# A change to a kernel

A Trainium2 kernel in raw Bass. Each change is traced through the code before it is run; then its result is given, and at the end why.

## The inputs

From the reference program:

~~~python
kernel_name = 'mk_decoder_preln_d2_seqx_r8_d2a8e2'
~~~

The reference program's inputs, by name, type and shape:

~~~text
x: float32 [16, 128, 128]
ctx_512: float32 [16, 120, 64]
L0_attn_W_in: float32 [128, 512]
L0_attn_W_delta: float32 [256, 256]
L0_attn_b_delta: float32 [256]
L0_attn_W_B: float32 [256, 16]
L0_attn_W_C: float32 [256, 16]
L0_attn_A_log: float32 [256, 16]
L0_attn_D_param: float32 [256]
L0_attn_W_out: float32 [256, 128]
L0_xattn_Wq: float32 [128, 128]
L0_xattn_bq: float32 [128]
L0_xattn_Wk: float32 [64, 128]
L0_xattn_bk: float32 [128]
L0_xattn_Wv: float32 [64, 128]
L0_xattn_bv: float32 [128]
L0_ffn_w_router: float32 [128, 8]
L0_ffn_w1: float32 [8, 128, 256]
L0_ffn_w3: float32 [8, 128, 256]
L0_ffn_w2: float32 [8, 256, 128]
L0_ffn_sw1: float32 [128, 256]
L0_ffn_sw3: float32 [128, 256]
L0_ffn_sw2: float32 [256, 128]
L1_attn_omega: float32 [1, 1, 256]
L1_attn_Win: float32 [512, 128]
L1_attn_Wl: float32 [256, 256]
L1_attn_bl: float32 [256]
L1_attn_Wv: float32 [256, 256]
L1_attn_bv: float32 [256]
L1_attn_Wout: float32 [128, 256]
L1_xattn_Wq: float32 [128, 128]
L1_xattn_bq: float32 [128]
L1_xattn_Wk: float32 [64, 128]
L1_xattn_bk: float32 [128]
L1_xattn_Wv: float32 [64, 128]
L1_xattn_bv: float32 [128]
L1_xattn_Wo: float32 [128, 128]
L1_xattn_bo: float32 [128]
L1_ffn_gate_wi: float32 [128, 512]
L1_ffn_gate_bi: float32 [512]
L1_ffn_gate_wo: float32 [512, 128]
L1_ffn_gate_bo: float32 [128]
L1_ffn_exp_wi: float32 [8, 128, 512]
L1_ffn_exp_bi: float32 [8, 512]
L1_ffn_exp_wo: float32 [8, 512, 128]
L1_ffn_exp_bo: float32 [8, 128]
~~~

## The kernel

This version passes the check below. Parts that the changes do not touch are left out, as marked.

~~~python
import numpy as np
import concourse.bass as bass
from concourse import mybir
from contextlib import ExitStack
F32 = mybir.dt.float32
BF16 = mybir.dt.bfloat16
F32R = mybir.dt.float32r
ALU = mybir.AluOpType
ACT = mybir.ActivationFunctionType
AX = mybir.AxisListType
P = 128
B, T, D = 16, 128, 128
N = B * T
GB = 4
NG = B // GB
GT = GB * T
DI = 256
HI = DI // P
NS = 16
LK, DC = 120, 64
E = 8
H0 = 256
# ... lines 23 to 25 left out
NH, DK = 16, 8
HQ = 4
EPS = 1e-5
SELU_L = 1.0507009873554805
SELU_A = 1.6732632423543772
SELU_LA = SELU_L * SELU_A
NLN = 6
C4 = 4
NC = T // C4
KG = GB * NC
SPAN = 8
NSPAN = NC // SPAN
DRIVE = 4
NDRIVE = NC // DRIVE
FIRST_ROUND = (10, 18, 26)
POOL_HC = (1, 4, 7, 10, 13)
EB = 8
def decoder_program(nc, a, out):
    with ExitStack() as ctx:
        def sb(name, shape, dt=F32):
            return ctx.enter_context(nc.sbuf_tensor(name, shape, dt))
        def sem(name):
            return ctx.enter_context(nc.semaphore(name))
        ps = ctx.enter_context(nc.psum_tensor("ps", [P, 8, GT], F32))
        X = sb("X", [P, B, D])
        LN = sb("LN", [P, 2, N])
# ... lines 52 to 68 left out
        small = sb("small", [P, 4, B])
        coef = sb("coef", [P, 4, HI])
        ebs = sb("ebs", [P, E + 1, M1])
        nones = diagD[:, 0, :]
        rvv = sb("rvv", [P, NG, C4])
        w = {}
        for name, shape in (
# ... lines 76 to 78 left out
            ("router0", [P, E]),
            ("omega", [P, HI]), ("Win1", [P, 4, P]), ("Wl", [P, HI, DI]), ("bl", [P, HI]), ("Wv", [P, HI, DI]),
            ("bv", [P, HI]), ("Wout1", [P, HI, D]),
            ("Wq1", [P, P]), ("bq1", [P, 1]), ("Wk1", [DC + 1, P]), ("Wv1", [DC + 1, P]), ("Wo1", [P, P]),
# ... lines 83 to 88 left out
        with nc.sbuf_tensor("R", [P, 4, 2, 2 * GT], F32) as R:
# ... lines 90 to 93 left out
        with nc.sbuf_tensor("G", [P, 6, HI, N], F32) as G:
# ... lines 95 to 99 left out
        S = {}
        for name in (
            "x_in0", "x_in1", "x_in2", "x_in3", "w_mamba", "w_ctx", "w_lru", "w_att", "w_gate", "w_e0a", "w_e0b", "w_e1a", "w_e1b", "out_sent",
            "const", "const_rest", "dve_step", "act_step", "pool_step",
            "ln_stats", "ln_scale", "ln_xn_a", "ln_xn_b", "ln_tr", "ln_xnT", "ln_lo", "w_upper", "w_split",
# ... lines 105 to 114 left out
            "gu_mm", "g_act", "g_hid", "gl_mm", "gl_read", "gl_cw", "wt_mm", "wt_ev", "eb_mm", "eb_res",
            "up1_mm", "act1", "hid1", "down1", "res1", "coef_done", "coef_sp", "omega_ln",
        ):
            S[name] = sem(name)
        class Chain:
            def __init__(self, eng, s):
                self.eng, self.s, self.n = eng, s, 0
            def __call__(self, ins):
                self.n += 1
                ins.then_inc(self.s, 1)
                self.eng.wait_ge(self.s, self.n)
# ... lines 126 to 129 left out
        def wait_hc(eng, i):
            if on_pool(i):
                eng.wait_ge(S["hc_pool"], n_pool(i))
            else:
                eng.wait_ge(S["hc"], n_dve(i))
        SPLIT = (0, 2, 3, 5)
        PARTS = ((0, 0), (0, 1), (1, 0))
# ... lines 137 to 141 left out
        GBUF = lambda i: G[:, i, :, :]
# ... lines 143 to 160 left out
        cwT = G[0:E, 5, 1, :].rearrange("p (b t) -> p b t", b=B)
        xi, z1, lam, vv, nb, ww = (GBUF(i) for i in range(6))
        wc = xi
        parts = lambda buf: buf.rearrange("p h (i g k) -> p h i g k", i=C4, g=NG)
        pos = lambda buf, g: parts(buf)[:, :, :, g, :]
        row = lambda buf, g: buf.rearrange("p (i g k) -> p i g k", i=C4, g=NG)[:, :, g, :]
        mix = lambda ap: ap.rearrange("p (i k) -> p i k", i=C4)
        sq = LN[:, 0, :].rearrange("p (j h i k) -> p j h i k", j=2, h=HI, i=C4)
        s_sb = LN[:, 0, :]
# ... lines 170 to 187 left out
        def h_span(i):
            first = i % 2 * HI * KG
            return ps[:, 2 + i // 2, first:first + HI * KG].rearrange("p (h g k) -> p h g k", h=HI, g=NG)
        def y_out(g, h):
            if h == 0:
                return r0[:, gcols(g)]
            return (R[:, 2, 0, :] if g < 2 else R[:, 3, 1, :])[:, g % 2 * GT:(g % 2 + 1) * GT]
# ... lines 195 to 211 left out
        def bank(i, n=1):
            return ps[:, i:i + n, :]
        by_position = lambda ap: ap.rearrange("p (b c i) -> p i c b", b=GB, i=C4)
        @block.sync
        def _(sp):
            for g in range(NG):
                sp.dma_start(X[:, gb(g), :], a["x"].rearrange("b t d -> t b d")[:, gb(g), :]).then_inc(S[f"x_in{g}"], 16)
            half = lambda ap: ap.rearrange("(k p) n -> p k n", p=P)
            row = lambda ap: ap.rearrange("(o n) -> o n", o=1)
            tiles = lambda ap: ap.rearrange("p (m n) -> p m n", n=P)
            def load(s, pairs):
                for name, src in pairs:
                    sp.dma_start(w[name][:], src).then_inc(S[s], 16)
# ... lines 225 to 227 left out
            load("w_ctx", (("ctxT", a["ctxT"]), ("Wq0", a["Wq0"]), ("bq0", a["bq0"]), ("Wk0", a["Wk0"]),
                           ("Wv0", a["Wv0"]), ("router0", a["router0"])))
            load("w_lru", (("Win1", tiles(a["Win1"])), ("Wl", half(a["Wl"])), ("bl", a["bl"]),
                           ("Wv", half(a["Wv"])), ("bv", a["bv"]), ("Wout1", half(a["Wout1"]))))
            load("w_att", (("Wq1", a["Wq1"]), ("bq1", a["bq1"]), ("Wk1", a["Wk1"]), ("Wv1", a["Wv1"]),
                           ("Wo1", a["Wo1"]), ("bo1", row(a["bo1"]))))
            load("w_gate", (("gate_wi", tiles(a["gate_wi"])), ("gate_bi", a["gate_bi"]),
                            ("gate_wo", half(a["gate_wo"])), ("gate_bo", row(a["gate_bo"])),
                            ("exp_bi", a["exp_bi"]), ("exp_bo", a["exp_bo"])))
            def expert0(slot, s, w1, w3, w2):
                sp.dma_start(ew0[:, slot, 0, :], w1).then_inc(S[s], 16)
                sp.dma_start(ew0[:, slot, 1, :], w3).then_inc(S[s], 16)
                sp.dma_start(ew0[:, slot, 2, :].rearrange("p (m n) -> p m n", m=M0), half(w2)).then_inc(S[s], 16)
# ... lines 241 to 248 left out
            def expert1(slot, s, e):
                sp.dma_start(ew1[:, slot, 0, :], a["exp_wi"][e]).then_inc(S[s], 16)
                sp.dma_start(ew1[:, slot, 1, :].rearrange("p (m n) -> p m n", m=M1), half(a["exp_wo"][e])).then_inc(S[s], 16)
# ... lines 252 to 261 left out
        def _(pool):
            step = Chain(pool, S["pool_step"])
            gp = nc.gpsimd
            def ln_scale(i, groups=range(NG)):
                for g in groups:
                    pool.wait_ge(S["ln_stats"], i * NG + g + 1)
                    step(gp.tensor_tensor(rstd[:, gb(g)], small[:, 0, gb(g)], mhalf[:, gb(g)], ALU.pow))
                    gp.tensor_tensor(shift[:, gb(g)], nmean[:, gb(g)], rstd[:, gb(g)], ALU.mult).then_inc(S["ln_scale"], 1)
            def split(n, src):
                step(gp.tensor_copy(whl[:, wslot(n), 0], src))
                gp.tensor_tensor(whl[:, wslot(n), 1], src, whl[:, wslot(n), 0].bitcast(F32), ALU.subtract).then_inc(S["w_split"], 1)
# ... lines 273 to 293 left out
            def drive(i):
                if i % NS == 0:
                    pool.wait_ge(S["dl_done"], 2 * (i // NS) + 2)
                pool.wait_ge(S["b_copied"], i + 1)
                if i >= 3:
                    pool.wait_ge(S["scanned"], i - 2)
                gp.tensor_tensor(halves(dBu[i % 3]), duT[:, :, gcols(i // NS)],
                                 Bsb[:, i % 4:i % 4 + 1, :].broadcast_to([P, HI, GT]), ALU.mult).then_inc(S["drive"], 1)
            def pool_hc(i):
                k = n_pool(i) - 1
                pool.wait_ge(S["scanned"], i + 1)
                pool.wait_ge(S["c_copied"], k + 1)
                if i >= 3:
                    pool.wait_ge(S["y_acc"], i - 2)
                gp.tensor_tensor(halves(hC[i % 3]), halves(hst[i % 3]),
                                 Csb[:, k % 2:k % 2 + 1, :].broadcast_to([P, HI, GT]), ALU.mult).then_inc(S["hc_pool"], 1)
# ... lines 310 to 318 left out
            def split_e0(e):
                pool.wait_ge(S["w_e0b" if e % 2 else "w_e0a"], 48 * (e // 2 + 1))
                if e >= 2:
                    pool.wait_ge(S["up_mm"], M0 * NG * (e - 1))
                split(N_E0 + e, ew0[:, e % 2, 0:2].rearrange("p w n -> p (w n)"))
# ... lines 324 to 326 left out
            for e in range(2, E + 1):
                split_e0(e)
            pool.wait_ge(S["w_lru"], 16 * 6)
            pool.wait_ge(S["up_mm"], M0 * NG * E)
            split(N_WIN1, w["Win1"][:].rearrange("p m n -> p (m n)"))
            ln_scale(3)
            pool.wait_ge(S["xz_ev"], 1)
            for g in range(NG):
                L, V, W, C = (pos(buf, g) for buf in (lam, vv, ww, wc))
# ... lines 336 to 360 left out
            def drive_of(q):
                pool.wait_ge(S["s_copied"], DRIVE * (q + 1))
                d, n = (buf.rearrange("p h (q k) -> p h q k", k=KG)[:, :, :, drive_cols(q)] for buf in (ww, nb))
                sk = s_sb.rearrange("p (q k) -> p q k", k=KG)[:, :, drive_cols(q)]
                step(gp.tensor_tensor(d, d, sk.unsqueeze(1).broadcast_to([P, HI, C4 * NG, GB * DRIVE]), ALU.mult))
                gp.tensor_tensor(d, d, n, ALU.add).then_inc(S["drive1"], 1)
            def gate(r, features):
                pool.wait_ge(S["h_ev"], 2 * (r + 1))
                pool.wait_ge(S["z_silu"], HI)
                for h in features:
                    for g in range(NG):
                        ins = gp.tensor_tensor(in_time(y_out(g, h), r), by_chunk(row(z1[:, h], g), r), by_chunk(row(vv[:, h], g), r), ALU.mult)
                ins.then_inc(S["gated"], 1)
            pool.wait_ge(S["u_done"], 3 * NG)
# ... lines 375 to 388 left out
            def keys(b):
                if b >= 2:
                    pool.wait_ge(S["hs_mm"], 2 * (b - 1))
                for i in range(2):
                    ins = gp.tensor_tensor(kz[:, b % 2, i, :].rearrange("p (j k) -> p j k", j=HQ),
                                           khl[:, i, b, :].unsqueeze(1).broadcast_to([P, HQ, LK]),
                                           hmask[:].unsqueeze(2).broadcast_to([P, HQ, LK]), ALU.mult)
                ins.then_inc(S["kz_ready"], 1)
# ... lines 397 to 415 left out
            def split_e1(e):
                pool.wait_ge(S["w_e1b" if e % 2 else "w_e1a"], 32 * (e // 2 + 1))
                if e >= 2:
                    pool.wait_ge(S["up1_mm"], M1 * NG * (e - 1))
                elif e == 1:
                    pool.wait_ge(S["gu_mm"], M1 * NG)
                split(N_E1 + e, ew1[:, e % 2, 0])
# ... lines 423 to 426 left out
        def _(act):
            sc = nc.scalar
            step = Chain(act, S["act_step"])
            def normalize(i, g):
                act.wait_ge(S["ln_scale"], i * NG + g + 1)
                for b in range(g * GB, g * GB + GB // 2):
                    ins = sc.activation(xn[:, b, :], X[:, b, :], ACT.Identity, scale=rstd[:, b:b + 1], bias=shift[:, b:b + 1])
                ins.then_inc(S["ln_xn_a"], 1)
            def copy_xnT(i, g):
                act.wait_ge(S["ln_tr"], i * NG + g + 1)
                src = bank(ln_bank(i, g))[:, 0, :]
                if i == 2:
                    sc.copy(xnT[:, gcols(g)], src)
                if i == 3:
                    sc.copy(row(xhl[:, 0], g).rearrange("p i (c b) -> p i c b", b=GB), by_position(src)).then_inc(S["ln_xnT"], 1)
                else:
                    sc.copy((xhl[:, 0] if i in SPLIT else xnT)[:, gcols(g)], src).then_inc(S["ln_xnT"], 1)
            def layer_norm(i):
                for g in range(NG + 1):
                    if g < NG:
                        normalize(i, g)
                    if g:
                        copy_xnT(i, g - 1)
# ... lines 450 to 463 left out
            for g in range(NG):
                for m in range(HI):
                    act.wait_ge(S["dl_mm"], HI * g + m + 1)
                    sc.activation(tmpT[:, m, gcols(g)], bank(2 * (g % 2) + m)[:, 0, :], ACT.Abs,
                                  bias=w["b_delta"][:, m:m + 1]).then_inc(S["dl_abs"], 1)
                act.wait_ge(S["dl_abs"], HI * (g + 1))
                sc.activation(tmpT[:, :, gcols(g)], tmpT[:, :, gcols(g)], ACT.Exp, scale=-1.0).then_inc(S["dl_exp"], 1)
            step(sc.activation(negA[:].rearrange("p h n -> p (h n)"), w["A_log"][:].rearrange("p h n -> p (h n)"), ACT.Exp))
            step(sc.mul(negA[:].rearrange("p h n -> p (h n)"), negA[:].rearrange("p h n -> p (h n)"), -1.0))
            step(sc.activation(coef[:, 1, :], w["omega"][:], ACT.Abs))
            step(sc.activation(coef[:, 1, :], coef[:, 1, :], ACT.Exp, scale=-1.0))
            sc.activation(coef[:, 1, :], coef[:, 1, :], ACT.Ln, bias=1.0).then_inc(S["omega_ln"], 1)
            for g in range(NG):
                act.wait_ge(S["dl_exp"], g + 1)
                sc.activation(tmpT[:, :, gcols(g)], tmpT[:, :, gcols(g)], ACT.Ln, bias=1.0).then_inc(S["dl_ln"], 1)
            def b_copy(i):
                act.wait_ge(S["b_bcast"], i + 1)
                if i >= 4:
                    act.wait_ge(S["drive"], i - 3)
                sc.copy(Bsb[:, i % 4, :], bank(4)[:, 0, :]).then_inc(S["b_copied"], 1)
            def c_copy(i):
                k = n_pool(i) - 1
                act.wait_ge(S["c_bcast"], i + 1)
                if k >= 2:
                    act.wait_ge(S["hc_pool"], k - 1)
                sc.copy(Csb[:, k % 2, :], bank(5)[:, 0, :]).then_inc(S["c_copied"], 1)
            b_copy(0)
            b_copy(1)
            for g in range(NG):
                act.wait_ge(S["dl_done"], 2 * g + 1)
                for n in range(NS):
# ... lines 495 to 497 left out
                    for m in range(HI):
                        sc.activation(
                            bank(2 * j + m)[:, 0, :].rearrange("p (b t) -> p b t", b=GB)[:, :, 1:T],
                            dT[:, m, gcols(g)].rearrange("p (b t) -> p b t", b=GB)[:, :, 1:T], ACT.Exp,
                            scale=negA[:, m, n:n + 1]).then_inc(S["decay"], 1)
                    if i + 2 < NG * NS:
                        b_copy(i + 2)
# ... lines 505 to 509 left out
            def keys_and_values(i, k_copy, v_copy):
                for g in range(NG):
                    normalize(i, g)
                    k_copy(g)
                    if g:
                        copy_xnT(i, g - 1)
                        v_copy(g - 1)
                copy_xnT(i, NG - 1)
                v_copy(NG - 1)
            def k0_copy(g):
                act.wait_ge(S["k_mm"], g + 1)
                sc.copy(kT[:, gb(g), :], bank(4 + g)[:, 0, 0:GB * LK].rearrange("p (b k) -> p b k", b=GB)).then_inc(S["k_ev"], 1)
            def v0_copy(g):
                act.wait_ge(S["v_mm"], g + 1)
                sc.copy(vS[0:LK, gb(g), :], bank(4 + g)[0:LK, 0, :].rearrange("p (b d) -> p b d", b=GB)).then_inc(S["v_ev"], 1)
            act.wait_ge(S["y_gated"], NG)
            keys_and_values(1, k0_copy, v0_copy)
            for g in range(NG):
                act.wait_ge(S["q_mm"], g + 1)
                sc.activation(qT[:, gcols(g)], bank(4 + g)[:, 0, :], ACT.Identity, bias=w["bq0"][:, 0:1]).then_inc(S["q_ev"], 1)
            for g in range(NG):
                act.wait_ge(S["sc_max"], g + 1)
                for b in range(GB):
                    sc.activation(pr[:, g * GB + b, :], bank(g)[:, 0, b * LK:(b + 1) * LK], ACT.Exp,
                                  bias=small[:, 1, g * GB + b:g * GB + b + 1],
                                  accum_out=small[:, 2, g * GB + b:g * GB + b + 1]).then_inc(S["sc_exp"], 1)
            def silu_up(i):
                for m in range(M0):
                    k = M0 * i + m
                    act.wait_ge(S["up_mm"], k + 1)
                    if i >= 2:
                        act.wait_ge(S["hid0"], k + 1 - 2 * M0)
                    sc.activation(sh[:, i % 2, m * GT:(m + 1) * GT], bank(m)[:, 0, :], ACT.Silu).then_inc(S["silu0"], 1)
            for g in range(NG):
                normalize(2, g)
                if 1 <= g < NG - 1:
                    copy_xnT(2, g - 1)
            for i in range((E + 1) * NG):
                silu_up(i)
                if i < 2:
                    copy_xnT(2, NG - 2 + i)
                if i == 3:
                    act.wait_ge(S["rt_sub"], 1)
                    sc.activation(router[:, 1, :, :], router[:, 0, :, :], ACT.Exp).then_inc(S["rt_exp"], 1)
            for g in range(NG):
                normalize(3, g)
                if g == NG - 2:
                    for c in range(NG - 1):
                        copy_xnT(3, c)
            act.wait_ge(S["coef_done"], 1)
            def xz_copy(g):
                for m in range(4):
                    act.wait_ge(S["xz_mm"], 4 * g + m + 1)
                    sc.copy(row((xi if m < HI else z1)[:, m % HI], g), mix(bank(4 + m)[:, 0, :])).then_inc(S["xz_ev"], 1)
            def carry_last(g):
                act.wait_ge(S["w_done"], g + 1)
                sc.copy(pos(wc, g)[:, :, 3], pos(ww, g)[:, :, 3]).then_inc(S["w3_done"], 1)
            def e_copy(g):
                act.wait_ge(S["dots_mm"], 2 * g + 2)
                sc.copy(row(cp, g)[:, 1:C4], e_psum.rearrange("p (i k) -> p i k", k=KG)).then_inc(S["e_ev"], 1)
            xz_copy(0)
            copy_xnT(3, NG - 1)
            xz_copy(1)
            for g in range(NG):
                for m in range(HI):
                    act.wait_ge(S["l_mm"], HI * g + m + 1)
                    sc.activation(row(lam[:, m], g), mix(bank(m)[:, 0, :]), ACT.Sigmoid, bias=w["bl"][:, m:m + 1])\
                        .then_inc(S["l_ev"], 1)
                for m in range(HI):
                    act.wait_ge(S["v2_mm"], HI * g + m + 1)
                    sc.activation(row(vv[:, m], g), mix(bank(2 - 2 * m)[:, 0, :]), ACT.Identity, bias=w["bv"][:, m:m + 1])\
                        .then_inc(S["v2_ev"], 1)
                act.wait_ge(S["v2_ev"], HI * (g + 1))
                if g >= 2:
                    act.wait_ge(S["vt_mm"], g - 1)
                sc.activation(sq[:, g % 2], pos(vv, g), ACT.Square).then_inc(S["sq_done"], 1)
                for m in range(HI):
                    act.wait_ge(S["l_ev"], HI * g + m + 1)
                    sc.activation(row(lam[:, m], g), row(lam[:, m], g), ACT.Exp, scale=coef[:, 2, m:m + 1])\
                        .then_inc(S["lam_done"], 1)
                if g + 2 < NG:
                    xz_copy(g + 2)
                if g >= 1:
                    carry_last(g - 1)
                if g >= 2:
                    e_copy(g - 2)
            carry_last(NG - 1)
            e_copy(NG - 2)
            e_copy(NG - 1)
            for m in range(HI):
                sc.activation(z1[:, m, :], z1[:, m, :], ACT.Silu).then_inc(S["z_silu"], 1)
            def last_local(c):
                if c >= 2:
                    act.wait_ge(S["r_h"], c - 1)
                sc.copy(ws[:, c % 2, :, :, C4 + 1].rearrange("p h (g b) -> p h g b", b=GB), ends(gl3, c)).then_inc(S["g3_in"], 1)
            def h_copy(r, q):
                act.wait_ge(S["h_read" if q == 0 else "h_done"], r + 1)
                for i in (2 * q, 2 * q + 1):
                    ins = sc.copy(parts(vv)[:, :, i, :, span_cols(r)], h_span(i))
                ins.then_inc(S["h_ev"], 1)
            for m in range(HI):
                sc.mul(w["Wout1"][:, m, :], w["Wout1"][:, m, :], -1.0).then_inc(S["z_silu"], 1)
            act.wait_ge(S["gl_done"], 3 * NG)
            act.wait_ge(S["vt_mm"], NG)
            last_local(0)
            for c in range(NC):
                if c + 1 < NC - 1:
                    last_local(c + 1)
                act.wait_ge(S["s_mm"], c + 1)
                if c < NC - 1:
                    act.wait_ge(S["r_w"], 2 * c + 2)
                sc.copy(s_sb.rearrange("p (q k) -> p q k", k=KG)[:, :, GB * c:GB * c + GB],
                        slot(c).rearrange("p (q b) -> p q b", b=GB)).then_inc(S["s_copied"], 1)
                for r, first in enumerate(FIRST_ROUND):
                    if c == first + 5:
                        h_copy(r, 0)
                    elif c == first + 8:
                        h_copy(r, 1)
            h_copy(2, 1)
            h_copy(3, 0)
            h_copy(3, 1)
            def k1_copy(g):
                act.wait_ge(S["hk_mm"], g + 1)
                sc.copy(khl[:, 0, gb(g), :].bitcast(F32R), bank(4 + g)[:, 0, 0:GB * LK].rearrange("p (b k) -> p b k", b=GB))\
                    .then_inc(S["hk_ev"], 1)
            def v1_copy(g):
                act.wait_ge(S["hv_mm"], g + 1)
                sc.copy(v1S[0:LK, gb(g), :], bank(4 + g)[0:LK, 0, :].rearrange("p (b d) -> p b d", b=GB)).then_inc(S["hv_ev"], 1)
            act.wait_ge(S["gated"], NSPAN + 1)
            keys_and_values(4, k1_copy, v1_copy)
            act.wait_ge(S["bo_mm"], 1)
            sc.copy(bo_b, bank(0)[:, 0, 0:P]).then_inc(S["bo_ev"], 1)
            for g in range(NG):
                act.wait_ge(S["hq_mm"], g + 1)
                sc.activation(qhl[:, 0, gcols(g)], bank(4 + g)[:, 0, :], ACT.Identity, bias=w["bq1"][:, 0:1]).then_inc(S["hq_ev"], 1)
            for b in range(B):
                for q in range(2):
                    i = 2 * b + q
                    hh = slice(8 * q, 8 * q + 8)
                    act.wait_ge(S["hs_sub"], i + 1)
                    if b:
                        act.wait_ge(S["ht_mm"], 4 * (b - 1) + 2 * q + 2)
                    sc.activation(e1[:, hh, :], p1[:, hh, :], ACT.Exp, scale=float(DK) ** -0.5).then_inc(S["hs_exp"], 1)
                    if b >= 2:
                        act.wait_ge(S["hd_mm"], b - 1)
# ... lines 655 to 664 left out
            def selu(i, slot, banks, lin_bias, exp_bias, mm_s, act_s):
                for m in range(M1):
                    act.wait_ge(S[mm_s], M1 * i + m + 1)
                    sc.activation(G[:, 0, slot, m * GT:(m + 1) * GT], banks[:, m, :], ACT.Exp, bias=exp_bias[m])
                    sc.activation(G[:, 1, slot, m * GT:(m + 1) * GT], banks[:, m, :], ACT.Relu, bias=lin_bias[m],
                                  scale=SELU_L).then_inc(S[act_s], 1)
            act.wait_ge(S["coef_sp"], 1)
            for g in range(NG):
# ... lines 673 to 684 left out
        def _(dve):
            v = nc.vector
            step = Chain(dve, S["dve_step"])
            def ln_stats(i, g):
                bs = range(g * GB, (g + 1) * GB)
                for b in bs:
                    ins = v.bn_stats(stats[:, b, :], X[:, b, :])
                step(ins)
                for b in bs:
                    ins = v.bn_aggr(mv[:, b, :], stats[:, b, :])
                step(ins)
                v.tensor_scalar(nmean[:, gb(g)], mv[:, gb(g), 0], -1.0, None, ALU.mult)
                v.tensor_scalar(small[:, 0, gb(g)], mv[:, gb(g), 1], EPS, None, ALU.add).then_inc(S["ln_stats"], 1)
            def ln_norm(i, g):
                dve.wait_ge(S["ln_scale"], i * NG + g + 1)
                for b in range(g * GB + GB // 2, (g + 1) * GB):
                    ins = v.tensor_scalar(xn[:, b, :], X[:, b, :], mv[:, b, 0:1], rstd[:, b:b + 1], ALU.subtract, ALU.mult)
                ins.then_inc(S["ln_xn_b"], 1)
            def ln_lower(i, g):
                dve.wait_ge(S["ln_xnT"], i * NG + g + 1)
                src = bank(ln_bank(i, g))[:, 0, :]
                if i == 3:
                    lo, hi = (row(xhl[:, j], g).rearrange("p i (c b) -> p i c b", b=GB) for j in (1, 0))
                    v.tensor_tensor(lo, by_position(src), hi.bitcast(F32), ALU.subtract).then_inc(S["ln_lo"], 1)
                else:
                    v.tensor_tensor(xhl[:, 1, gcols(g)], src, xhl[:, 0, gcols(g)].bitcast(F32), ALU.subtract).then_inc(S["ln_lo"], 1)
            def layer_norm(i, complete, beside=lambda g: None):
                for g in range(NG + 2):
                    if g < NG:
                        complete(g)
                        ln_stats(i, g)
                    if 1 <= g <= NG:
                        ln_norm(i, g - 1)
                    if g >= 2 and i in SPLIT:
                        ln_lower(i, g - 2)
                    if g >= 2:
                        beside(g - 2)
            def compare(val, experts):
                for e in experts:
                    if e:
                        ins = v.tensor_tensor(pair[:, 0, :, e, 0:e], val[:, :, 0:e], val[:, :, e:e + 1].broadcast_to([P, B, e]), ALU.is_ge)
                    if e < E - 1:
                        ins = v.tensor_tensor(pair[:, 0, :, e, e + 1:E], val[:, :, e + 1:E],
                                              val[:, :, e:e + 1].broadcast_to([P, B, E - 1 - e]), ALU.is_gt)
                step(ins)
            def weigh(val, cw):
                step(v.tensor_scalar(router[:, 3], router[:, 2], 1.5, None, ALU.is_lt))
                step(v.tensor_tensor(router[:, 4], router[:, 3], val, ALU.mult))
                step(v.tensor_reduce(small[:, 3, :], router[:, 4], AX.X, ALU.add))
                step(v.reciprocal(small[:, 1, :], small[:, 3, :]))
                return v.tensor_tensor(cw, router[:, 4], small[:, 1, :].unsqueeze(2).broadcast_to([P, B, E]), ALU.mult)
            def x_ready(g):
                dve.wait_ge(S[f"x_in{g}"], 16)
                if g == NG - 1:
                    dve.wait_ge(S["w_upper"], 1)
                    v.tensor_tensor(whl[:, wslot(0), 1], w["W_in"][:].rearrange("p m n -> p (m n)"),
                                    whl[:, wslot(0), 0].bitcast(F32), ALU.subtract).then_inc(S["w_split"], 1)
# ... lines 742 to 744 left out
            for m in range(HI):
                v.tensor_scalar(diagD[:, m, :], ident[:], w["D_param"][:, m:m + 1], None, ALU.mult).then_inc(S["diag_ready"], 1)
            def bc_split(g):
                dve.wait_ge(S["bc_mm"], g + 1)
                psBC = bank(4 + g)[0:2 * NS, 0, :]
                rem = yT[0:2 * NS, 0, gcols(g)]
                mid = yT[0:2 * NS, 1, gcols(g)].bitcast(BF16)[:, 0:GT]
                step(v.tensor_copy(bc3[0:32, gcols(g)], psBC))
                step(v.tensor_tensor(rem, psBC, bc3[0:32, gcols(g)], ALU.subtract))
                step(v.tensor_copy(mid, rem))
                v.tensor_copy(bc3[32:64, gcols(g)], mid)
                v.tensor_tensor(bc3[64:96, gcols(g)], rem, mid, ALU.subtract).then_inc(S["bc_split"], 1)
            def relu_delta(g):
                for m in range(HI):
                    dve.wait_ge(S["dl_abs"], HI * g + m + 1)
                    v.tensor_scalar(dT[:, m, gcols(g)], bank(2 * (g % 2) + m)[:, 0, :], w["b_delta"][:, m:m + 1], 0.0,
                                    ALU.add, ALU.max).then_inc(S["dl_relu"], 1)
            def delta_and_drive(g):
                dve.wait_ge(S["dl_ln"], g + 1)
                dve.wait_ge(S["dl_relu"], HI * (g + 1))
                v.tensor_tensor(dT[:, :, gcols(g)], dT[:, :, gcols(g)], tmpT[:, :, gcols(g)], ALU.add).then_inc(S["dl_done"], 1)
                dve.wait_ge(S["dl_done"], 2 * g + 1)
                v.tensor_tensor(duT[:, :, gcols(g)], dT[:, :, gcols(g)], uT[:, :, gcols(g)], ALU.mult).then_inc(S["dl_done"], 1)
            bc_split(0)
            bc_split(1)
            for g in range(NG):
                relu_delta(g)
                if g + 2 < NG:
                    bc_split(g + 2)
            dve.wait_ge(S["dl_relu"], HI * NG)
            for j in range(4):
                v.memset(bank(j)[:, 0, :].rearrange("p (b t) -> p b t", b=GB)[:, :, 0:1], 0.0)
            delta_and_drive(0)
            def scan(i):
                j = i % 2
                if i >= 3:
                    wait_hc(dve, i - 3)
                dve.wait_ge(S["decay"], HI * i + HI)
                dve.wait_ge(S["drive"], i + 1)
                v.tensor_tensor_scan(hst[i % 3], bank(2 * j, 2).rearrange("p h n -> p (h n)"), dBu[i % 3], 0.0,
                                     ALU.mult, ALU.add).then_inc(S["scanned"], 1)
            def gate_y(g):
                dve.wait_ge(S["y_acc"], (g + 1) * NS)
                v.tensor_tensor(yT[:, :, gcols(g)], bank(6, 2), zT[:, :, gcols(g)], ALU.mult).then_inc(S["y_gated"], 1)
            scan(0)
            for i in range(NG * NS):
                g, n = divmod(i, NS)
                if i + 1 < NG * NS:
                    scan(i + 1)
                if not on_pool(i):
                    dve.wait_ge(S["scanned"], i + 1)
                    dve.wait_ge(S["c_bcast"], i + 1)
                    if i >= 3:
                        dve.wait_ge(S["y_acc"], i - 2)
                    v.tensor_tensor(hC[i % 3].rearrange("p (h n) -> p h n", h=HI),
                                    hst[i % 3].rearrange("p (h n) -> p h n", h=HI),
                                    bank(5).broadcast_to([P, HI, GT]), ALU.mult).then_inc(S["hc"], 1)
                if n == 1 and g:
                    gate_y(g - 1)
                if n == NS // 2 and g + 1 < NG:
                    delta_and_drive(g + 1)
            gate_y(NG - 1)
            def add_out(done, res):
                def complete(g):
                    dve.wait_ge(S[done], g + 1)
                    v.tensor_tensor(X[:, gb(g), :], X[:, gb(g), :], bank(g)[:, 0, :].rearrange("p (b d) -> p b d", b=GB),
                                    ALU.add).then_inc(S[res], 1)
                    dve.wait_ge(S[res], g + 1)
                return complete
            layer_norm(1, add_out("a_out", "a_res"))
            step(v.tensor_scalar(coef[:, 0, :], w["omega"][:], 0.0, None, ALU.max))
            dve.wait_ge(S["omega_ln"], 1)
            step(v.tensor_tensor(coef[:, 3, :], coef[:, 0, :], coef[:, 1, :], ALU.add))
            v.tensor_scalar(coef[:, 2, :], coef[:, 3, :], -8.0, None, ALU.mult).then_inc(S["coef_done"], 1)
            for g in range(NG):
                dve.wait_ge(S["sc_mm"], g + 1)
                v.tensor_reduce(small[:, 1, gb(g)], bank(g)[:, 0, 0:GB * LK].rearrange("p (b k) -> p b k", b=GB), AX.X,
                                ALU.max, negate=True).then_inc(S["sc_max"], 1)
            for g in range(NG):
                dve.wait_ge(S["pt_mm"], g + 1)
                v.tensor_copy(prT[0:LK, gb(g), :], bank(4 + g)[0:LK, 0, :].rearrange("p (b q) -> p b q", b=GB)).then_inc(S["pt_ev"], 1)
            def add_attended(g):
                dve.wait_ge(S["sc_exp"], GB * (g + 1))
                step(v.reciprocal(small[:, 3, gb(g)], small[:, 2, gb(g)]))
                dve.wait_ge(S["pv_mm"], g + 1)
                for b in range(GB):
                    bi = g * GB + b
                    v.scalar_tensor_tensor(X[:, bi, :], bank(g)[:, 0, b * D:(b + 1) * D], small[:, 3, bi:bi + 1], X[:, bi, :],
                                           ALU.mult, ALU.add).then_inc(S["pv_res"], 1)
                dve.wait_ge(S["pv_res"], GB * (g + 1))
            for g in range(NG):
                add_attended(g)
                ln_stats(2, g)
                if g >= 1:
                    ln_norm(2, g - 1)
                if g >= 2:
                    ln_lower(2, g - 2)
            ln_norm(2, NG - 1)
            def subtract_top_logit():
                dve.wait_ge(S["rt_mm"], 1)
                lg = bank(6)[:, 0, 0:B * E].rearrange("p (b e) -> p b e", b=B)
                step(v.tensor_reduce(small[:, 1, :], lg, AX.X, ALU.max))
                v.tensor_tensor(router[:, 0], lg, small[:, 1, :].unsqueeze(2).broadcast_to([P, B, E]), ALU.subtract)\
                    .then_inc(S["rt_sub"], 1)
                v.memset(pair[:, 0].rearrange("p b e f -> p b (e f)")[:, :, 0:E * E:E + 1], 0.0)
            def add_expert(i, cw, e, dn, rs):
                g = i % NG
                dve.wait_ge(S[dn], i + 1)
                for b in range(GB):
                    bi = g * GB + b
                    ins = v.scalar_tensor_tensor(X[:, bi, :], bank(4 + i % 2)[:, 0, b * D:(b + 1) * D], cw[:, bi, e:e + 1],
                                                 X[:, bi, :], ALU.mult, ALU.add)
                ins.then_inc(S[rs], 1)
            def hidden(i):
                if i >= 2:
                    dve.wait_ge(S["down0"], i - 1)
                for m in range(M0):
                    dve.wait_ge(S["silu0"], M0 * i + m + 1)
                    v.tensor_tensor(hidr[:, i % 2, m * GT:(m + 1) * GT], sh[:, i % 2, m * GT:(m + 1) * GT],
                                    bank(2 + m)[:, 0, :], ALU.mult).then_inc(S["hid0"], 1)
            def add_gated(i):
                if i >= NG:
                    dve.wait_ge(S["res0"], i - NG + 1)
                add_expert(i, cw0, i // NG - 1 if i >= NG else E, "down0", "res0")
            probs = router[:, 1]
            for i in range((E + 1) * NG + 1):
                if i < (E + 1) * NG:
                    hidden(i)
                if 1 <= i != NG + 1:
                    if i == NG + 2:
                        weigh(probs, cw0[:, :, 0:E]).then_inc(S["rt_cw"], 1)
                        dve.wait_ge(S["rt_cw"], 1)
                        add_gated(NG)
                    add_gated(i - 1)
# ... lines 879 to 897 left out
            def chunk_products(g):
                L = pos(lam, g)
                if g >= 2:
                    dve.wait_ge(S["vp_done"], g - 1)
                step(v.tensor_tensor(prod[:, g % 2, 0], L[:, :, 0], L[:, :, 1], ALU.mult))
                step(v.tensor_tensor(prod[:, g % 2, 1], prod[:, g % 2, 0], L[:, :, 2], ALU.mult))
                v.tensor_tensor(carry[:, :, g * KG:(g + 1) * KG], prod[:, g % 2, 1], L[:, :, 3], ALU.mult).then_inc(S["pl_done"], 1)
            def states_within_chunk(g):
                L, N = pos(lam, g), pos(nb, g)
                if g >= 2:
                    dve.wait_ge(S["e_in"], g - 1)
                to = (gl12[:, g % 2, 0], gl12[:, g % 2, 1], gl3[:, :, g * KG:(g + 1) * KG])
                for i in range(1, C4):
                    before = N[:, :, 0] if i == 1 else to[i - 2]
                    step(v.tensor_tensor(to[i - 1], L[:, :, i], before, ALU.mult))
                    v.tensor_tensor(to[i - 1], to[i - 1], N[:, :, i], ALU.add).then_inc(S["gl_done"], 1)
                    dve.wait_ge(S["gl_done"], 3 * g + i)
            def solve(g):
                dve.wait_ge(S["dots_mm"], 2 * g + 2)
                dve.wait_ge(S["vp_done"], g + 1)
                dve.wait_ge(S["e_ev"], g + 1)
                U, c_i = pos(vv, g), row(cp, g)
                for j in range(C4 - 1):
                    n, done = 3 - j, 3 * g + j
# ... lines 922 to 933 left out
            for g in range(NG):
                lam_g, vv_g, ww_g = (pos(buf, g) for buf in (lam, vv, ww))
                dve.wait_ge(S["vt_mm"], g + 1)
                v.reciprocal(rvv[:, g, :], bank(3)[:, 0, 0:C4]).then_inc(S["rvv_done"], 1)
# ... lines 938 to 940 left out
                dve.wait_ge(S["vv_mm"], g + 1)
                v.scalar_tensor_tensor(ww_g, vv_g, -2.0, mix(bank(3)[:, 0, :]).unsqueeze(1).broadcast_to([P, HI, C4, KG]),
                                       ALU.mult, ALU.mult).then_inc(S["vv_read"], 1)
                dve.wait_ge(S["vv_read"], g + 1)
# ... lines 945 to 951 left out
            def piece(r, k):
# ... lines 953 to 963 left out
                else:
                    if r and i % 2 == 0:
                        dve.wait_ge(S["h_ev"], 2 * r - 1 + i // 2)
                    if i == 0:
                        for h in range(HI):
                            step(v.tensor_tensor(*(ap.rearrange("p g (c b) -> p g c b", b=GB) for ap in (o[:, h], of(lam)[:, h])),
                                                 h_all[:, SPAN * r:SPAN * (r + 1), h].rearrange("p c (g b) -> p g c b", b=GB), ALU.mult))
                    else:
                        ins = v.tensor_tensor(o, of(lam), h_span(i - 1), ALU.mult)
                        if i == 2:
                            ins.then_inc(S["h_read"], 1)
# ... lines 975 to 1018 left out
            for g in range(NG):
                ins = v.tensor_tensor(in_time(y_out(g, 0), 3), by_chunk(row(z1[:, 0], g), 3), by_chunk(row(vv[:, 0], g), 3), ALU.mult)
            ins.then_inc(S["gated"], 1)
            def k_lower(g):
                dve.wait_ge(S["hk_ev"], g + 1)
                v.tensor_tensor(khl[:, 1, gb(g), :].bitcast(F32R), bank(4 + g)[:, 0, 0:GB * LK].rearrange("p (b k) -> p b k", b=GB),
                                khl[:, 0, gb(g), :], ALU.subtract).then_inc(S["hk_lo"], 1)
# ... lines 1026 to 1030 left out
            def subtract_max(b, q):
                hh = slice(8 * q, 8 * q + 8)
                dve.wait_ge(S["hs_mm"], 2 * b + q + 1)
                sc2 = bank(2 * q, 2)[:, :, 0:HQ * LK].rearrange("p g (j k) -> p g j k", j=HQ)
                top8 = small[:, 1, hh].rearrange("p (g j) -> p g j", j=HQ)
                step(v.tensor_reduce(top8, sc2, AX.X, ALU.max))
                if b:
                    dve.wait_ge(S["hs_exp"], 2 * b - 1 + q)
                v.tensor_tensor(p1[:, hh, :].rearrange("p (g j) k -> p g j k", j=HQ), sc2,
                                top8.unsqueeze(3).broadcast_to([P, 2, HQ, LK]), ALU.subtract).then_inc(S["hs_sub"], 1)
            def divide_by_sums(b):
                dve.wait_ge(S["hd_mm"], b + 1)
                v.reciprocal(rsum, bank(6 + b % 2)[:, 0, P:2 * P]).then_inc(S["hd_inv"], 1)
                dve.wait_ge(S["hd_inv"], b + 1)
                if b:
                    dve.wait_ge(S["hw_mm"], b)
                v.tensor_tensor(oT, bank(6 + b % 2)[:, 0, 0:P], rsum, ALU.mult).then_inc(S["ho_ev"], 1)
# ... lines 1048 to 1068 left out
            dve.wait_ge(S["w_gate"], 16 * 6)
            v.tensor_scalar(ebs[:, 0, :], w["gate_bi"][:], SELU_L, None, ALU.mult)
            v.tensor_scalar(ebs[:, 1:, :], w["exp_bi"][:], SELU_L, None, ALU.mult).then_inc(S["coef_sp"], 1)
            def selu_sum(i, slot, a_s, h_s):
                for q in range(2):
                    half = slice(q * GT * M1 // 2, (q + 1) * GT * M1 // 2)
                    dve.wait_ge(S[a_s], M1 * i + (q + 1) * M1 // 2)
                    step(v.tensor_scalar(G[:, 0, slot, half], G[:, 0, slot, half], 1.0, 1.0, ALU.min, ALU.subtract))
                    ins = v.scalar_tensor_tensor(G[:, 2, slot, half], G[:, 0, slot, half], SELU_LA, G[:, 1, slot, half], ALU.mult,
                                                 ALU.add)
                ins.then_inc(S[h_s], 1)
# ... lines 1080 to 1100 left out
            selu_sum(1, 1, "act1", "hid1")
            step(v.tensor_scalar(router[:, 3], router[:, 2], 1.5, None, ALU.is_lt))
            step(v.tensor_tensor(router[:, 4], router[:, 3], le, ALU.mult))
            step(v.tensor_tensor(small[:, 3, :], top[:, :, 0], top[:, :, 1], ALU.add))
# ... lines 1105 to 1126 left out
        def _(pe):
            mm = nc.tensor.matmul
            def transpose_xn(i, g):
                for b in range(GB):
                    if b % (GB // 2) == 0:
                        pe.wait_ge(S["ln_xn_b" if b else "ln_xn_a"], i * NG + g + 1)
                    ins = nc.tensor.transpose(bank(ln_bank(i, g))[:, 0, b * T:(b + 1) * T], xn[:, g * GB + b, :], ident[:])
                ins.then_inc(S["ln_tr"], 1)
            def down(i, ks, lhs, rhs, o, width=D):
                for b in range(GB):
                    for k in range(ks):
                        ins = mm(bank(o)[:, 0, b * width:(b + 1) * width], lhs(k, b), rhs(k), start=k == 0, stop=k == ks - 1)
                return ins
            def up(out, n, m, g):
                for k, (i, j) in enumerate(PARTS):
                    rhs = row(xhl[:, j], g) if n == N_WIN1 else xhl[:, j, gcols(g)]
                    ins = mm(mix(out) if n == N_WIN1 else out, whl[:, wslot(n), i, m * P:(m + 1) * P], rhs, start=k == 0, stop=k == 2)
                return ins
            pe.wait_ge(S["const"], 1)
# ... lines 1146 to 1174 left out
            def broadcast(bank_i, r, g, s):
                mm(bank(bank_i)[:, 0, :], sel[:, r, :], bc3[:, gcols(g)],
                   start=True, stop=True).then_inc(S[s], 1)
            def b_row(i):
                if i:
                    pe.wait_ge(S["b_copied"], i)
                broadcast(4, i % NS, i // NS, "b_bcast")
            def c_row(i):
                if i and on_pool(i - 1):
                    pe.wait_ge(S["c_copied"], n_pool(i - 1))
                elif i:
                    pe.wait_ge(S["hc"], n_dve(i - 1))
                broadcast(5, i % NS + NS, i // NS, "c_bcast")
            def y_sum(i):
                wait_hc(pe, i)
                for m in range(HI):
                    ins = mm(bank(6 + m)[:, 0, :], ident[:], hC[i % 3][:, m * GT:(m + 1) * GT], start=False,
                             stop=i % NS == NS - 1, skip_group_check=True)
                ins.then_inc(S["y_acc"], 1)
# ... lines 1194 to 1246 left out
            def router_logits():
                pe.wait_ge(S["ln_xnT"], 3 * NG)
                pe.wait_ge(S["ln_lo"], 2 * NG - 1)
                for b in range(B):
                    ins = mm(bank(6)[:, 0, b * E:(b + 1) * E], xnT[:, b * T:(b + 1) * T], w["router0"][:], start=True, stop=True)
                ins.then_inc(S["rt_mm"], 1)
# ... lines 1253 to 1279 left out
            for g in range(NG - 1):
                transpose_xn(3, g)
            pe.wait_ge(S["w_lru"], 16 * 6)
            pe.wait_ge(S["w_split"], N_WIN1 + 1)
            def xz(g):
                pe.wait_ge(S["ln_lo"], 2 * NG + g + 1)
                if g == 0:
                    pe.wait_ge(S["res0"], (E + 1) * NG)
                for m in range(4):
                    if g:
                        pe.wait_ge(S["xz_ev"], 4 * g - 3 + m)
                    up(bank(4 + m)[:, 0, :], N_WIN1, m, g).then_inc(S["xz_mm"], 1)
            def lam_or_v(g, wt, banks, done, freed):
                for m in range(HI):
                    if freed[m][1] > 0:
                        pe.wait_ge(S[freed[m][0]], freed[m][1])
                    for k in range(HI):
                        ins = mm(mix(bank(banks[m])[:, 0, :]), wt[:, k, m * P:(m + 1) * P], row(xi[:, k], g),
                                 start=k == 0, stop=k == HI - 1)
                    ins.then_inc(S[done], 1)
            def v_dot_v(g):
                pe.wait_ge(S["sq_done"], g + 1)
                if g:
                    pe.wait_ge(S["vv_read"], g)
                for i in range(C4):
                    for k in range(HI):
                        ins = mm(bank(3)[:, 0, i:i + 1], sq[:, g % 2, k, i], ones[:, 0:1], start=k == 0, stop=k == HI - 1)
                ins.then_inc(S["vt_mm"], 1)
            def spread_reciprocal(g):
                pe.wait_ge(S["rvv_done"], g + 1)
                for i in range(C4):
                    ins = mm(bank(3)[:, 0, i * KG:(i + 1) * KG], rvv[:, g, i:i + 1].broadcast_to([P, P]), ident[:], start=True, stop=True)
                ins.then_inc(S["vv_mm"], 1)
# ... lines 1313 to 1345 left out
            def s_known(c):
                if c >= 2:
                    pe.wait_ge(S["s_copied"], c - 1)
                mm(slot(c), ident[:], cp.rearrange("p (q k) -> p q k", k=KG)[:, :, GB * c:GB * c + GB], start=True, stop=False,
                   skip_group_check=True)
# ... lines 1351 to 1385 left out
            def head_scores(b, q):
                pe.wait_ge(S["kz_ready"], b + 1)
                for n, (i, j) in enumerate(((0, 0), (0, 1), (1, 0))):
                    for r in range(2 * q, 2 * q + 2):
                        rows = slice(32 * r, 32 * r + 32)
                        ins = mm(bank(r)[:, 0, 0:HQ * LK], qhl[rows, i, b * T:(b + 1) * T], kz[rows, b % 2, j, :],
                                 start=n == 0, stop=n == 2)
                ins.then_inc(S["hs_mm"], 1)
            def head_transposes(b, q):
                pe.wait_ge(S["hs_exp"], 2 * b + q + 1)
                for r in (2 * q, 2 * q + 1):
                    if 4 * b + r >= 2:
                        pe.wait_ge(S["ht_ev"], 4 * b + r - 1)
                    for j in range(HQ):
                        ins = nc.tensor.transpose(bank(4 + r % 2)[0:LK, 0, j * T:(j + 1) * T], e1[:, HQ * r + j, :], ident[:])
                    ins.then_inc(S["ht_mm"], 1)
            def head_values(b):
                pe.wait_ge(S["ht_ev"], 4 * b + 4)
                pe.wait_ge(S["vz_ready"], b + 1)
                if b >= 2:
                    pe.wait_ge(S["hw_res"], b - 1)
                for j in range(HQ):
                    for r in range(4):
                        rows = slice(32 * r, 32 * r + 32)
                        ins = mm(bank(6 + b % 2)[rows, 0, 0:P], vz[0:LK, b % 2, j, rows], eT[0:LK, b % 2, HQ * r + j, :],
                                 start=j == 0, stop=j == HQ - 1)
                ins.then_inc(S["hv_sum"], 1)
            def head_sums(b):
                for j in range(HQ):
                    for r in range(4):
                        rows = slice(32 * r, 32 * r + 32)
                        ins = mm(bank(6 + b % 2)[rows, 0, P:2 * P], omask[0:LK, j, :], eT[0:LK, b % 2, HQ * r + j, :],
                                 start=j == 0, stop=j == HQ - 1)
                ins.then_inc(S["hd_mm"], 1)
            def head_out(b):
                pe.wait_ge(S["ho_ev"], b + 1)
                mm(bank(6 + b % 2)[:, 0, 2 * P:3 * P], oT, w["Wo1"][:], start=True, stop=True).then_inc(S["hw_mm"], 1)
# ... lines 1423 to 1446 left out
            def logits(g):
                pe.wait_ge(S["g_hid"], g + 1)
                for b in range(GB):
                    o = bank(4 + g)[:, 0, b * D:(b + 1) * D]
                    for m in range(M1):
                        mm(o, G[:, 2, g % 2, m * GT + b * T:m * GT + (b + 1) * T], w["gate_wo"][:, m, :], start=m == 0, stop=False)
                    ins = mm(o, ones[0:1, :], w["gate_bo"][:], start=False, stop=True)
                ins.then_inc(S["gl_mm"], 1)
# ... lines 1455 to 1502 left out
def kernel(**inputs):
# ... lines 1504 to 1507 left out
    I = {k: _np.asarray(v) for k, v in inputs.items()}
# ... lines 1509 to 1514 left out
    for l, x in ((0, "L0_xattn_"), (1, "L1_xattn_")):
        lay[f"Wq{l}"], lay[f"bq{l}"] = I[x + "Wq"], I[x + "bq"]
        lay[f"Wk{l}"] = _np.concatenate([I[x + "Wk"], I[x + "bk"][None]], 0)
        lay[f"Wv{l}"] = _np.concatenate([I[x + "Wv"], I[x + "bv"][None]], 0)
    lay["Wo1"], lay["bo1"] = I["L1_xattn_Wo"], I["L1_xattn_bo"]
    lay["router0"] = I["L0_ffn_w_router"]
    for name in ("w1", "w3", "w2", "sw1", "sw3", "sw2"):
        lay[name] = I["L0_ffn_" + name]
    lay["omega"] = I["L1_attn_omega"].reshape(DI)
    lay["bl"], lay["bv"] = I["L1_attn_bl"], I["L1_attn_bv"]
    for name, src in (("Win1", "Win"), ("Wl", "Wl"), ("Wv", "Wv"), ("Wout1", "Wout")):
        lay[name] = I["L1_attn_" + src].T
    for name in ("gate_wi", "gate_bi", "gate_wo", "gate_bo", "exp_wi", "exp_wo", "exp_bo"):
        lay[name] = I["L1_ffn_" + name]
    lay["exp_bi"] = I["L1_ffn_exp_bi"].reshape(E, M1, P).transpose(2, 0, 1)
    for name in ("b_delta", "D_param", "omega", "bl", "bv", "bq0", "bq1", "gate_bi"):
        lay[name] = lay[name].reshape(-1, P).T
    nc = _bacc.Bacc("TRN2", target_bir_lowering=False, num_devices=1)
    arrays, args = {}, {}
    for name, v in lay.items():
        v = _np.ascontiguousarray(v)
        arrays[f"in_{name}_dram"] = v
        args[name] = nc.dram_tensor(f"in_{name}_dram", v.shape, _mybir.dt.from_np(v.dtype), kind="ExternalInput").ap()
    res = nc.dram_tensor("out_0_dram", (B, T, D), F32, kind="ExternalOutput").ap()
# ... lines 1539 to 1542 left out
~~~

## The check

Each version is built for the chip and then run in the instruction-level simulator with its race detector on. The run must end, and the outputs must be finite and agree with the reference within bounds. A version can fail by a data race, a semaphore race, a deadlock, NaN or inf, wrong values, a read of memory that it has not written, or a refusal by the build. The simulator fills memory that was never written with NaN and refuses most reads of bytes that still belong to an earlier tile. The race detector takes semaphore waits and drains, with what follows from them, as order. Queue order serves between TensorE's matmuls and transposes, except in the row-tile case below; on another engine it does not order a compute instruction's write after an earlier compute instruction's read, whatever the distance. It also counts as data races, when nothing orders them, two engines on one PSUM bank and 32-partition quadrant, reads included; two matmuls from different row tiles of one tiling mode into one bank and quadrant; and two Pool instructions in which different Q7 cores both read or both write the same 16 partitions, the cores being counted from each operand's start partition. A wait on an engine's compute instruction covers its earlier compute instructions. Most reads of SBUF or PSUM bytes last written under another tensor's name are refused, padding included.

## Change 1, to the kernel above

~~~diff
--- before.py
+++ after.py
@@ -573,7 +573,7 @@
             for g in range(NG):
                 for m in range(HI):
                     act.wait_ge(S["l_mm"], HI * g + m + 1)
-                    sc.activation(row(lam[:, m], g), mix(bank(m)[:, 0, :]), ACT.Sigmoid, bias=w["bl"][:, m:m + 1])\
+                    sc.activation(row(lam[:, m], g), mix(bank(m)[:, 0, :]), ACT.Tanh, bias=w["bl"][:, m:m + 1], scale=0.5)\
                         .then_inc(S["l_ev"], 1)
                 for m in range(HI):
                     act.wait_ge(S["v2_mm"], HI * g + m + 1)
@@ -585,7 +585,7 @@
                 sc.activation(sq[:, g % 2], pos(vv, g), ACT.Square).then_inc(S["sq_done"], 1)
                 for m in range(HI):
                     act.wait_ge(S["l_ev"], HI * g + m + 1)
-                    sc.activation(row(lam[:, m], g), row(lam[:, m], g), ACT.Exp, scale=coef[:, 2, m:m + 1])\
+                    sc.activation(row(lam[:, m], g), row(lam[:, m], g), ACT.Exp, bias=coef[:, 2, m:m + 1], scale=coef[:, 2, m:m + 1])\
                         .then_inc(S["lam_done"], 1)
                 if g + 2 < NG:
                     xz_copy(g + 2)
@@ -815,7 +815,9 @@
             step(v.tensor_scalar(coef[:, 0, :], w["omega"][:], 0.0, None, ALU.max))
             dve.wait_ge(S["omega_ln"], 1)
             step(v.tensor_tensor(coef[:, 3, :], coef[:, 0, :], coef[:, 1, :], ALU.add))
-            v.tensor_scalar(coef[:, 2, :], coef[:, 3, :], -8.0, None, ALU.mult).then_inc(S["coef_done"], 1)
+            dve.wait_ge(S["w_lru"], 16 * 6)
+            step(v.tensor_scalar(w["bl"][:], w["bl"][:], 0.5, None, ALU.mult))
+            v.tensor_scalar(coef[:, 2, :], coef[:, 3, :], -4.0, None, ALU.mult).then_inc(S["coef_done"], 1)
             for g in range(NG):
                 dve.wait_ge(S["sc_mm"], g + 1)
                 v.tensor_reduce(small[:, 1, gb(g)], bank(g)[:, 0, 0:GB * LK].rearrange("p (b k) -> p b k", b=GB), AX.X,
~~~

### Trace

1. The diff, in order.
   - Activation engine, lambda loop: `ACT.Sigmoid, bias=w["bl"]` becomes `ACT.Tanh, bias=w["bl"], scale=0.5`. It reads PSUM banks 0 and 1 and writes `lam`.
   - Activation engine, second pass: `ACT.Exp` gains `bias=coef[:, 2, m:m + 1]` beside the same column as scale.
   - Vector engine, after layer_norm(1): a wait on `w_lru` at 96, an in-place halving of `w["bl"]` through `step`, and the factor for `coef[:, 2]` goes from -8 to -4.

2. Algebra. ACTIVATE computes func(scale * in + bias), as the Trainium skill's ScalarE page states. Tanh therefore sees 0.5·x + bl', with bl' = 0.5·bl, which is (x + bl)/2. Since sigmoid(u) = (1 + tanh(u/2))/2, the old exponent -8·sp·sigmoid(u) equals -4·sp·(1 + tanh(u/2)). The new Exp computes c·t + c with c = -4·sp. The two are equal. Could another reader of `coef[:, 2]` still expect -8? The printed readers are only this Exp. `coef[:, 0]`, `coef[:, 1]` and `coef[:, 3]` are unchanged. Values close.

3. Precision. For t near -1, c·t + c cancels. The affine is one fused multiply-add with a single rounding, so the error is that of tanh, about 1e-7 times |c|, and the exponent changes by that absolute amount. lam is then near 1 with a relative error of about 1e-6. Closed by the size of c.

4. Who writes `w["bl"]` before the halving? The sync engine: `load("w_lru", ...)` issues Win1, Wl, bl, Wv, bv, Wout1, six DMAs of 16 each, so 96 in all. `dve.wait_ge(S["w_lru"], 16 * 6)` is the full count, hence all six have landed. The same threshold is used by Pool and PE. The semaphore has no other printed increment, so the wait is met only by all six. Closed.

5. Can that wait deadlock? The DMAs of `w_lru` follow `w_ctx` in the sync queue; lines 225 to 227 are before them and lines 241 to 261 come after the definition. The printed `load("w_lru")` has no wait in front of it, and the first expert refill that must wait can only come later if it sits after these loads. The order printed has w_lru, w_att and w_gate before `expert0` is even defined. The vector engine waits here before its `sc_max` work, while the DMA depends on nothing from it. Closed by that order.

6. Does the halving reach the Activation engine's read? Activation executes `act.wait_ge(S["coef_done"], 1)` before `xz_copy(0)` and before the lambda loop. `coef_done` is incremented by the tensor_scalar on `coef[:, 2]`, which follows `step(...)` of the halving; `Chain.__call__` adds an increment of `dve_step` and a wait on it. So the halving has completed before coef is issued. Order closes for all g and m, from g=0, m=0 to g=3, m=1.

7. Does the coef read keep its order? `step(... coef[:, 3, :] ...)` was waited before; the new step lies between and adds only one more to `dve_step`. The chain counts `self.n` in Python, so later waits shift by one consistently. Any literal wait on `dve_step` elsewhere is not printed; the name is used only through Chain in the printed lines.

8. Is `w["bl"]` read elsewhere, for example by an unprinted line on another engine? The printed reader is the Activation line alone. In place: input and output coincide exactly, shape [P, HI] = [128, 2] fp32. This is full overlap, not partial, so the shifted-overlap hazard does not arise.

9. Could `bl` memory share storage with something? `w` tensors come from a list of separate names, with `bl` as [P, HI], written once by DMA. The halving runs once, outside any loop over g. Closed.

10. Operand legality. `bias` and `scale` may both be [128,1] pointer operands; the skill's ScalarE page allows immediates or per-partition pointers for each, and `normalize` already passes both. Tanh with immediate scale 0.5 and pointer bias is the same form as Exp with `bias` and a float scale. Tanh is in the exp set, so no missing table. In-place `lam` read waits on `l_ev` at `HI * g + m + 1`, unchanged.

11. Does anyone read `lam` between Tanh and Exp? `chunk_products` and the Pool readers need `lam_done`, or lines left out (336 to 360). The printed `l_ev` waiter is the Activation loop itself. PE reuse of banks 0 and 1 hangs on `freed` semaphores whose arguments are not printed; the increments keep their place.

12. Weighing: no fault is found. The riskiest access is the in-place write of `w["bl"]`, closed before by the `w_lru` wait at 96 and after by `step` plus `coef_done`. A pass is forecast, the tolerance on tanh being the small remaining doubt.

Verdict before the run: it passes the check (chance of passing: 93 in 100).

### Result

The version passed the check. It also gave the right result on a Trainium2 chip.

## Why change 1 passed

A near version failed with a data race:

~~~text
RaceCondition: Single-core race (core 0)
READ(w_bl) without proper synchronization with prior op WRITE(w_bl) that updates w_lru to 48, but this READ only waited on w_lru >= 0. The prior op is SDMA packets on HWDGE queue of SP (qSPDynamicHW) engines 0,1,2,3,4,5,6,7,8,9,10,11,12,13,14,15 (#20 on engine 0).
Prior Instruction I-72 :  SP DMACopy out=[dt.float32@w_bl_set:[[2, 128], [1, 2]]] in=[dt.float32@in_bl_dram_set:[[2, 128], [1, 2]]] queue=qSPDynamicHW mode=Copy oob_is_err=True cce_op=AluOpType.bypass single_packet=False ant_dge_precooked=True  update:S[w_lru]+=16
[cut]
~~~

From that version to this one:

~~~diff
--- before.py
+++ after.py
@@ -816,4 +816,5 @@
             dve.wait_ge(S["omega_ln"], 1)
             step(v.tensor_tensor(coef[:, 3, :], coef[:, 0, :], coef[:, 1, :], ALU.add))
+            dve.wait_ge(S["w_lru"], 16 * 6)
             step(v.tensor_scalar(w["bl"][:], w["bl"][:], 0.5, None, ALU.mult))
             v.tensor_scalar(coef[:, 2, :], coef[:, 3, :], -4.0, None, ALU.mult).then_inc(S["coef_done"], 1)
~~~

The easiest place to break was the new vector-engine access to `w["bl"]`. Those bytes come from one of the six DMAs that `load("w_lru", ...)` issues, each adding 16 to `w_lru`. `dve.wait_ge(S["w_lru"], 16 * 6)` asks for 96, which only all six complete transfers can reach, so the bias has landed before `step(v.tensor_scalar(w["bl"][:], w["bl"][:], 0.5, None, ALU.mult))` reads it.

The near version lacked exactly that wait. Its message names a READ of `w_bl` that "only waited on w_lru >= 0" against the DMA that brings `w_lru` to 48, the third load (Win1, Wl, bl).

The DMA skill page supplies the rule: the data has landed only once the full increment has arrived. Because the six DMAs share one semaphore, and engine completions of later DMAs can fill a lower count, the total of 96 is the safe threshold.

Downstream, `step` waits for the halving, then the `coef[:, 2, :]` instruction increments `coef_done`. `act.wait_ge(S["coef_done"], 1)` precedes the Tanh that reads the halved bias. The algebra agrees: with sp the softplus in `coef[:, 3, :]`, -8·sp·sigmoid(u) = -4·sp·(1 + tanh(u/2)).

The trace in hindsight. Steps 4 and 6 decided it: 6 × 16 = 96 before the halving, `step` plus `coef_done` after it. 

Step 5's freedom from deadlock leaned on unprinted lines around the loads; the finished run settles it. Step 7's remark on other literal `dve_step` waits and step 11's on `freed` and the left-out Pool readers also rested on unprinted code, and the pass settles them for the simulator. Step 8's question about other readers of `bl` rested on unprinted code too. Step 3's error estimate was rough; the agreement with the reference, in the simulator and on the chip, settles it for these inputs.

To carry over. When a change makes a new engine touch a DMA-loaded weight, check that this engine waits for the full count of every DMA that can be in flight with it on that semaphore, or waits for an engine that did, and that the old reader is ordered after the rewrite.
